# A change to a kernel

A Trainium2 kernel in Tile. Each change is traced through the code before it is run; then its result is given, and at the end why.

## The reference

~~~python
import numpy as np
import jax
import jax.numpy as jnp
def _softmax(x, axis=-1):
    return jax.nn.softmax(x, axis=axis)
def _gelu(x):
    return jax.nn.gelu(x, approximate=True)
def _silu(x):
    return jax.nn.silu(x)
def _sigmoid(x):
    return jax.nn.sigmoid(x)
def _layernorm(x, axis=-1, eps=1e-5):
    m = jnp.mean(x, axis=axis, keepdims=True)
    v = jnp.var(x, axis=axis, keepdims=True)
    return (x - m) / jnp.sqrt(v + eps)
def _scatter_add(tgt, idx, src, axis=0):
    return tgt.at[idx].add(src)
def _segment_sum(src, seg, n):
    return jax.ops.segment_sum(src, seg, n)
kernel_name = 'mk_adj_resnorm_d2_adj_128_096363'
def setup_inputs(seed: int = 0):
    np.random.seed(seed)
    _w = jnp.asarray
    def _rec_inputs():
        import jax
        import jax.numpy as jnp
        _gk = jax.random.key(seed)
        x = -6.503e-05 + 0.07158 * jax.random.normal(jax.random.fold_in(_gk, 1), (2708, 128), jnp.float32)
        _w = (1.0 + jnp.arange(2708, dtype=jnp.float32)) ** -0.5
        _w = _w / _w.mean()
        _pij = jnp.clip(0.0014771 * _w[:, None] * _w[None, :], 0.0, 1.0)
        _a = jax.random.uniform(jax.random.fold_in(_gk, 2), (2708, 2708)) < _pij
        _a = jnp.logical_or(_a, jnp.eye(2708, dtype=bool))
        _af = _a.astype(jnp.float32)
        _af = _af / jnp.maximum(_af.sum(-1, keepdims=True), 1.0)
        adj = _af
        return x, adj
    x, adj = _rec_inputs()
    def _L0_gnn_setup():
        import jax, jax.numpy as jnp
        import numpy as np
        EPS = 1e-05
        MIN_NORM = 1e-15
        def _norm(x):
            return jnp.maximum(jnp.linalg.norm(x, axis=-1, keepdims=True), MIN_NORM)
        def _artanh(x):
            return jnp.arctanh(jnp.clip(x, -1.0 + EPS, 1.0 - EPS))
        def expmap0(u):
            un = _norm(u)
            return jnp.tanh(un) * u / un
        def logmap0(y):
            yn = _norm(y)
            return _artanh(yn) * y / yn
        def mobius_matvec(W, x):
            mx = x @ W
            xn = _norm(x)
            mxn = _norm(mx)
            res = jnp.tanh(mxn / xn * _artanh(xn)) * mx / mxn
            zero = jnp.all(mx == 0.0, axis=-1, keepdims=True)
            return jnp.where(zero, 0.0, res)
        def mobius_scalar_mul(r, x):
            xn = _norm(x)
            return jnp.tanh(r * _artanh(xn)) * x / xn
        def _clamp_abs(x, eps=1e-10):
            return jnp.where(x >= 0.0, jnp.maximum(x, eps), jnp.minimum(x, -eps))
        key = jax.random.key(seed)
        k1, k2, k3 = jax.random.split(key, 3)
        N, D_IN, D_OUT = (8192, 128, 128)
        AVG_DEG = 64.0
        v = 0.1 * jax.random.normal(k1, (N, D_IN), dtype=jnp.float32)
        X = expmap0(v)
        mask = (jax.random.uniform(k2, (N, N)) < AVG_DEG / N).astype(jnp.float32)
        mask = mask + jnp.eye(N, dtype=jnp.float32)
        A_hat = mask / mask.sum(-1, keepdims=True)
        W = jax.random.uniform(k3, (D_IN, D_OUT), dtype=jnp.float32)
        return {'X': X, 'A_hat': A_hat, 'W': W}
    _L0_gnn_all = _L0_gnn_setup()
    _L0_gnn_in = {k: v for k, v in _L0_gnn_all.items() if k in ('W', )}
    del _L0_gnn_all
    def _L1_gnn_setup():
        import jax, jax.numpy as jnp
        import numpy as np
        LN_EPS = 1e-05
        key = jax.random.key(seed)
        ks = jax.random.split(key, 6)
        N, D = (1024, 128)
        return {'node_feats': jax.random.normal(ks[0], (N, D), dtype=jnp.float32), 'adj': jax.random.uniform(ks[1], (N, N), dtype=jnp.float32), 'msg_w': jax.random.normal(ks[2], (D, 2 * D), dtype=jnp.float32) * 0.05, 'msg_b': jax.random.normal(ks[3], (D,), dtype=jnp.float32) * 0.05, 'upd_w': jax.random.normal(ks[4], (D, 2 * D), dtype=jnp.float32) * 0.05, 'upd_b': jax.random.normal(ks[5], (D,), dtype=jnp.float32) * 0.05, 'ln_w': jnp.ones((D,), dtype=jnp.float32), 'ln_b': jnp.zeros((D,), dtype=jnp.float32)}
    _L1_gnn_all = _L1_gnn_setup()
    _L1_gnn_in = {k: v for k, v in _L1_gnn_all.items() if k in ('msg_w', 'msg_b', 'upd_w', 'upd_b', 'ln_w', 'ln_b', )}
    del _L1_gnn_all
    return {
        "x": x,
        "adj": adj,
        "L0_gnn_W": _L0_gnn_in["W"],
        "L1_gnn_msg_w": _L1_gnn_in["msg_w"],
        "L1_gnn_msg_b": _L1_gnn_in["msg_b"],
        "L1_gnn_upd_w": _L1_gnn_in["upd_w"],
        "L1_gnn_upd_b": _L1_gnn_in["upd_b"],
        "L1_gnn_ln_w": _L1_gnn_in["ln_w"],
        "L1_gnn_ln_b": _L1_gnn_in["ln_b"],
    }
def reference(x, adj, L0_gnn_W, L1_gnn_msg_w, L1_gnn_msg_b, L1_gnn_upd_w, L1_gnn_upd_b, L1_gnn_ln_w, L1_gnn_ln_b):
    import jax
    import jax.numpy as jnp
    def _L0_gnn_ref(X, A_hat, W):
        import jax, jax.numpy as jnp
        import numpy as np
        EPS = 1e-05
        MIN_NORM = 1e-15
        def _norm(x):
            return jnp.maximum(jnp.linalg.norm(x, axis=-1, keepdims=True), MIN_NORM)
        def _artanh(x):
            return jnp.arctanh(jnp.clip(x, -1.0 + EPS, 1.0 - EPS))
        def expmap0(u):
            un = _norm(u)
            return jnp.tanh(un) * u / un
        def logmap0(y):
            yn = _norm(y)
            return _artanh(yn) * y / yn
        def mobius_matvec(W, x):
            mx = x @ W
            xn = _norm(x)
            mxn = _norm(mx)
            res = jnp.tanh(mxn / xn * _artanh(xn)) * mx / mxn
            zero = jnp.all(mx == 0.0, axis=-1, keepdims=True)
            return jnp.where(zero, 0.0, res)
        def mobius_scalar_mul(r, x):
            xn = _norm(x)
            return jnp.tanh(r * _artanh(xn)) * x / xn
        def _clamp_abs(x, eps=1e-10):
            return jnp.where(x >= 0.0, jnp.maximum(x, eps), jnp.minimum(x, -eps))
        XW = mobius_matvec(W, X)
        sq = jnp.sum(XW * XW, axis=-1, keepdims=True)
        gamma = 2.0 / jnp.maximum(1.0 - sq, EPS)
        nominator = A_hat @ (gamma * XW)
        denominator = _clamp_abs(A_hat @ (gamma - 1.0))
        two_mean = nominator / denominator
        m = mobius_scalar_mul(0.5, two_mean)
        r = A_hat.sum(-1, keepdims=True)
        AXW = mobius_scalar_mul(r, m)
        return expmap0(jax.nn.relu(logmap0(AXW)))
    def _L1_gnn_ref(node_feats, adj, msg_w, msg_b, upd_w, upd_b, ln_w, ln_b):
        import jax, jax.numpy as jnp
        import numpy as np
        LN_EPS = 1e-05
        D = node_feats.shape[-1]
        s = node_feats @ msg_w[:, :D].T
        d = node_feats @ msg_w[:, D:].T
        messages = jax.nn.gelu(s[:, None, :] + d[None, :, :] + msg_b, approximate=False)
        aggregated = jnp.einsum('ijd,ij->id', messages, adj)
        combined = jnp.concatenate([node_feats, aggregated], axis=-1)
        new_feats = combined @ upd_w.T + upd_b
        h = jax.nn.gelu(new_feats, approximate=False) + node_feats
        mu = jnp.mean(h, axis=-1, keepdims=True)
        var = jnp.var(h, axis=-1, keepdims=True)
        return (h - mu) / jnp.sqrt(var + LN_EPS) * ln_w + ln_b
    x = _layernorm(x + _L0_gnn_ref(x, adj, L0_gnn_W), axis=-1)
    x = _layernorm(x + _L1_gnn_ref(x, adj, L1_gnn_msg_w, L1_gnn_msg_b, L1_gnn_upd_w, L1_gnn_upd_b, L1_gnn_ln_w, L1_gnn_ln_b), axis=-1)
    return x
~~~

## The kernel

This version passes the check below. Parts that the changes do not touch are left out, as marked.

~~~python
from contextlib import ExitStack
import numpy as np
import concourse.bass as bass
import concourse.tile as tile
from concourse import mybir
from concourse.masks import make_identity
from concourse._compat import with_exitstack
F32 = mybir.dt.float32
U32 = mybir.dt.uint32
BF16 = mybir.dt.bfloat16
I32 = mybir.dt.int32
AF = mybir.ActivationFunctionType
OP = mybir.AluOpType
AX = mybir.AxisListType
P = 128
BALL_EPS = 1e-5
MIN_NORM = 1e-15
DEN_EPS = 1e-10
LN_EPS = 1e-5
MAGIC = 1597463007.0
FAR = 6.103033
BREAKS = (11, 18)
CHUNKS = [(0, 16), (16, 22)]
GROUPS = [(0, 8), (8, 6), (14, 4), (18, 2), (20, 2)]
EARLY = 8
SPLIT = 16
RING = 7
def group_of(b):
    if b == 0:
        return [
            [(0, 1, 8), (1, 2, 8)],
            [(2, 4, 8), (4, 6, 4), (6, 8, 4)],
            [(8, 10, 4), (10, 12, 4), (12, 14, 4), (14, 16, 4)],
            [(16, 19, 4), (19, 22, 4)],
        ]
    s = [4, 2, 2, 1] if b == 1 else [2, 1, 1, 1] if b < 9 else [1] * 4
    return [[(0, 4, s[0]), (4, 8, s[1]), (8, 16, s[2]), (16, 22, s[3])]]
TILES = [6, 6, 5, 3, 8, 7, 5, 5, 4, 4, 4, 4, 4, 3, 3, 4, 3, 3, 3, 3, 3, 3, 3, 2, 1]
LATE = [0, 0, 0, 3, 2, 3, 2, 2, 1, 1, 2, 2, 2, 1, 1, 2, 1, 1, 2, 1, 2, 2, 2, 1, 1]
SPAN = 8192.0
def lists():
    out, t, c = [], 0, 0
    for b in range(22):
        for groups in group_of(b):
            n, late = TILES[len(out)], LATE[len(out)]
            wa = 8 * sum(g[2] for g in groups if g[0] < SPLIT)
            wb = 8 * sum(g[2] for g in groups if g[0] >= SPLIT)
            wa, wb = wa + 8 * (wa > 0), wb + 8 * (wb > 0)
            out.append((b, groups, c, wa, wb, t, n, late))
            t += n
            c += wa + wb
    return out, t, c
# ... lines 53 to 63 left out
):
    nc = tc.nc
    N, D = adj.shape[0], P
    assert N % 2 == 0
    NB = (N + P - 1) // P
    NP = NB * P
    rows = [min(P, N - b * P) for b in range(NB)]
    full = NB if rows[-1] == P else NB - 1
    LISTS, NT, NC = lists()
    CMAX = max(v[3] + v[4] for v in LISTS)
    NL = len(LISTS)
    TMAX = max(TILES)
    const = ctx.enter_context(tc.tile_pool(name="const", bufs=1))
    big = ctx.enter_context(tc.tile_pool(name="big", bufs=1))
    sc = ctx.enter_context(tc.tile_pool(name="sc", bufs=1))
    ps = ctx.enter_context(tc.tile_pool(name="ps", bufs=2, space=bass.MemoryType.PSUM))
    pk = const.tile([P, pack.shape[1]], F32, name="pk")
    nc.scalar.dma_start(pk, pack)
    w0_sb, wT, rowvec, o = pk[:, :D], pk[:, D : 5 * D].rearrange("p (i d) -> p i d", d=D), {}, 5 * D
    for name in ("ub", "lw", "lb", "mbr"):
        rowvec[name] = pk[:, o : o + D]
        o += D
    mb, dg = pk[:, o : o + 1], pk[:, o + 1 : o + 1 + NB]
    xT = big.tile([P, NP], F32, name="xT")
    x_sb = big.tile([P, NB, D], F32, name="x_sb")
    for q, (to, of) in enumerate(((xT, x_t), (x_sb.rearrange("p b d -> p (b d)"), x_nm))):
# ... lines 90 to 92 left out
    ident = const.tile([P, P], F32, name="ident")
    make_identity(nc, ident)
    ones = const.tile([P, P], F32, name="ones")
    nc.gpsimd.memset(ones, 1.0)
    nhalf = const.tile([P, 1], F32, name="nhalf")
    nc.gpsimd.memset(nhalf, -0.5)
    ones_b = const.tile([P, P], BF16, name="ones_b")
    nc.gpsimd.memset(ones_b, 1.0)
    tri = const.tile([P, P], BF16, name="tri")
    nc.gpsimd.affine_select(
        tri, ones_b, pattern=[[1, P]], compare_op=OP.is_gt, fill=0.0, base=0, channel_multiplier=-1
    )
    loose = dict(allow_small_or_imprecise_dtypes=True)
    iota = const.tile([P, TMAX * P], F32, name="iota")
    nc.gpsimd.iota(iota, pattern=[[1, TMAX * P]], base=0, channel_multiplier=0, **loose)
    iotaN = const.tile([P, P], F32, name="iotaN")
    nc.gpsimd.tensor_scalar(iotaN, iota[:, :P], float(N), 1.0, op0=OP.mult, op1=OP.add)
    nc.gpsimd.tensor_scalar_add(iota, iota, 0.5)
    place = const.tile([P, TMAX], F32, name="place")
    nc.gpsimd.iota(place, pattern=[[P, TMAX]], base=1, channel_multiplier=1, **loose)
    nc.gpsimd.tensor_scalar(place, place, SPAN, float(SPLIT * P), op0=OP.mult, op1=OP.add)
    zs = []
    for i in range(2):
        z = const.tile([P, CMAX + 1], F32, name=f"z{i}")
        nc.gpsimd.iota(z[:, 0:1], pattern=[[0, 1]], base=0, channel_multiplier=1, **loose)
        nc.gpsimd.tensor_scalar(z[:, 0:1], z[:, 0:1], float(N), 1.0, op0=OP.mult, op1=OP.add)
        zs.append(z)
    key = const.tile([P, SPLIT], I32, name="key")
    nc.gpsimd.iota(key, pattern=[[-1, SPLIT]], base=127 + 23, channel_multiplier=0)
    nc.vector.tensor_scalar(key, key, 23, None, op0=OP.logical_shift_left)
    kd = const.tile([P, SPLIT, P], BF16, name="kd")
    nc.gpsimd.affine_select(
        kd,
        key.bitcast(F32).unsqueeze(2).to_broadcast([P, SPLIT, P]),
        pattern=[[0, SPLIT], [-1, P]],
        compare_op=OP.is_equal,
        fill=0.0,
        base=0,
        channel_multiplier=1,
    )
    mrow = const.tile([1, 4, P], BF16, name="mrow")
    nc.gpsimd.iota(mrow, pattern=[[0, 4], [-1, P]], base=P, channel_multiplier=0, **loose)
    R = big.tile([P, NT, P], F32, name="R")
    J = const.tile([P, NT], U32, name="J")
    V = const.tile([P, NT], F32, name="V")
    rid = const.tile([P, NT], F32, name="rid")
    top = const.tile([P, NC], F32, name="top")
    limit = const.tile([P, NT], F32, name="limit")
    nc.gpsimd.memset(limit, N - 1.0)
    for _, _, _, wa, wb, t0, n, late in LISTS:
        if n > late:
            nc.gpsimd.memset(limit[:, t0 : t0 + n - late], SPLIT * P - 1.0)
    deg = const.tile([P, NL, 3], F32, name="deg")
    nc.gpsimd.memset(deg, 0.0)
    oe = const.tile([P, NL, 2], F32, name="oe")
    signs = const.tile([P, NB], F32, name="signs")
    poss = const.tile([P, NL], F32, name="poss")
    cap = const.tile([P, NL], F32, name="cap")
    least = const.tile([P, NL], F32, name="least")
    for l, (_, _, _, wa, wb, _, n, late) in enumerate(LISTS):
        nc.gpsimd.memset(cap[:, l : l + 1], float(n * P))
        nc.gpsimd.memset(least[:, l : l + 1], float((n - late) * P if wa and wb else 0))
    of_block = {b: [l for l, v in enumerate(LISTS) if v[0] == b] for b in range(NB)}
    def gather(o, src, at):
        nc.gpsimd.indirect_dma_start(
            out=o, out_offset=None, in_=src, in_offset=bass.IndirectOffsetOnAxis(ap=at, axis=0)
        )
    mx = big.tile([P, NB, D], F32, name="mx")
    y = big.tile([P, NB, D + 2], F32, name="y")
    nom = big.tile([P, NB, D + 2], F32, name="nom")
    def bank(name, bufs=2):
        return ps.tile([P, 512], F32, name=name, bufs=bufs)
    def flat(t):
        return t.rearrange("p b d -> p (b d)")
    def wide(t, n):
        return t.unsqueeze(1).to_broadcast([P, n, D])
    count = [0]
    def cols(n):
        count[0] += 1
        return sc.tile([P, n], F32, name=f"c{count[0]}")
    def rsqrt(v, n, pool=None):
        if pool is None:
            h, t, o = cols(n).bitcast(I32), cols(n), cols(n)
        else:
            h = pool.tile([P, n], I32, name="rh")
            t = pool.tile([P, n], F32, name="rt")
            o = pool.tile([P, n], F32, name="ro")
        nc.vector.tensor_scalar(h, v.bitcast(I32), 1, None, op0=OP.arith_shift_right)
        nc.vector.tensor_scalar(o.bitcast(I32), h, -1.0, MAGIC, op0=OP.mult, op1=OP.add)
        for _ in range(3):
            nc.vector.tensor_mul(t, o, o)
            nc.vector.scalar_tensor_tensor(t, t, -0.5, v, op0=OP.mult, op1=OP.mult)
            nc.vector.scalar_tensor_tensor(o, t, 1.5, o, op0=OP.add, op1=OP.mult)
        return o
    def root(ss, n):
        a, o = cols(n), cols(n)
        nc.vector.tensor_scalar_max(a, ss, MIN_NORM * MIN_NORM)
        q = rsqrt(a, n)
        nc.vector.tensor_mul(o, a, q)
        return o, q
    def artanh(v, n):
# ... lines 194 to 207 left out
        return p
    def touch(func, after):
        nc.scalar.activation(cols(1), after[:, 0:1], func)
    stream = ctx.enter_context(tc.tile_pool(name="stream", bufs=2))
    small = ctx.enter_context(tc.tile_pool(name="small", bufs=2))
    edge = ctx.enter_context(tc.tile_pool(name="edge", bufs=2))
    fin = ctx.enter_context(tc.tile_pool(name="fin", bufs=2))
    ss_x, ss_m = cols(NB), cols(NB)
    touch(AF.Ln, ones)
    quads = [(g, min(4, NB - g)) for g in range(0, NB, 4)]
    for g, n in quads:
        mp = bank("kx")
# ... lines 220 to 222 left out
        setup = nc.scalar.copy(flat(mx[:, g : g + n, :]), mp[:, : n * P])
        t = small.tile([P, 4, D], F32, name="work", bufs=3)
        nc.vector.tensor_mul(t[:, :n, :], mx[:, g : g + n, :], mx[:, g : g + n, :])
        nc.vector.tensor_reduce(ss_m[:, g : g + n], t[:, :n, :], axis=AX.X, op=OP.add)
    for b in range(NB):
        t = small.tile([P, D], F32, name="junk")
        setup = nc.scalar.activation(t, x_sb[:, b, :], AF.Square, accum_out=ss_x[:, b : b + 1])
# ... lines 230 to 246 left out
    nc.vector.memset(y[:, :, D + 1 : D + 2], 1.0)
    nc.vector.tensor_scalar(y[:, :, D], v, 2.0, -1.0, op0=OP.mult, op1=OP.add)
    for g, n in quads:
        nc.vector.tensor_mul(
            y[:, g : g + n, :D], mx[:, g : g + n, :], c[:, g : g + n].unsqueeze(2).to_broadcast([P, n, D])
        )
    ss, ssp = cols(NB), cols(NB)
    def layer0(b):
        aT = stream.tile([P, NB, P], F32, name="aT")
        nc.sync.dma_start(aT, adj_t[b])
        sgn = stream.tile([P, NB, P], BF16, name="sgn", bufs=1)
        nc.scalar.activation(sgn, aT, AF.Sign, accum_out=signs[:, b : b + 1])
        op = bank("mp")
        for j in range(NB):
            if j in BREAKS:
                yield
            nc.tensor.matmul(
                op[:, : D + 2], lhsT=aT[:, j, :], rhs=y[:, j, :], start=(j == 0), stop=(j == NB - 1)
            )
        nc.vector.scalar_tensor_tensor(
            nom[:, b, :], y[:, b, :], dg[:, b : b + 1], op[:, : D + 2], op0=OP.mult, op1=OP.add
        )
        v, t = nom[:, b, :D], small.tile([P, D], F32, name="junk")
        nc.scalar.activation(t, v, AF.Square, accum_out=ss[:, b : b + 1])
        t = small.tile([P, D], F32, name="junk_p", bufs=1)
        nc.vector.scalar_tensor_tensor(
            t, v, 0.0, v, op0=OP.max, op1=OP.mult, accum_out=ssp[:, b : b + 1]
        )
        yield sgn
    def keys(l, sgn):
        b, groups, c0, wa, wb, *_ = LISTS[l]
        w = len(groups) * P
        kp = bank("kx")
        nc.tensor.matmul(
            kp[:, :w], lhsT=ones_b[0:1, :], rhs=mrow.rearrange("p g m -> p (g m)")[:, :w], start=True, stop=False
        )
        for i, (j0, j1, _) in enumerate(groups):
            for j in range(j0, j1):
                q = j if j0 < SPLIT else j - SPLIT + 10
                nc.tensor.matmul(
                    kp[:, i * P : (i + 1) * P], lhsT=sgn[:, j, :], rhs=kd[:, q, :], start=False,
                    stop=(i == len(groups) - 1 and j == j1 - 1),
                )
        c = c0 + 8 * (wa > 0)
        for i, (_, _, S) in enumerate(groups):
            seg = kp[:, i * P : (i + 1) * P].rearrange("p (m s) -> p s m", s=S)
            for s in range(S):
                nc.vector.max(top[:, c : c + 8], seg[:, s, :])
                c += 8
        t = small.tile([P, 4 * P], BF16, name="junk_s", bufs=1)
        nc.scalar.activation(t[:, :w], kp[:, :w], AF.Sign, accum_out=poss[:, l : l + 1])
    EXP = 0x7F800000
    def extract(l):
        b, groups, c0, wa, wb, t0, n, late = LISTS[l]
        C = wa + wb
        def tmp(name, dt=F32, w=CMAX):
            return small.tile([P, w], dt, name=name)[:, :C]
# ... lines 304 to 306 left out
        nc.vector.tensor_scalar(
            lead.bitcast(I32)[:, u0:u1], tk.bitcast(I32)[:, u0:u1], EXP, None, op0=OP.bitwise_and
        )
        nc.vector.tensor_tensor(rest[:, u0:u1], tk[:, u0:u1], lead[:, u0:u1], op=OP.subtract)
        if wa:
            nc.vector.max(tk[:, 0:8], rest[:, 8:wa])
# ... lines 313 to 315 left out
        parts = [(k, s) for k, s in ((0, slice(0, wa)), (1, slice(wa, C))) if s.stop > s.start]
# ... lines 317 to 320 left out
        whole = tmp("whole", I32)
        nc.scalar.copy(whole, tk)
        op = bank("sel", 1)
        db = small.tile([P, 3], BF16, name="db")
# ... lines 325 to 328 left out
        mid = small.tile([P, 2], F32, name="mid")
        nc.vector.scalar_tensor_tensor(mid, op[:, 0:2], -2.0, deg[:, l, 1:3], op0=OP.mult, op1=OP.subtract)
        for k, _ in parts:
            first = n - late if k and wa else 0
            dl = deg[:, l, k + 1 : k + 2]
            for k0 in range(first, n, 4):
                k1 = min(n, k0 + 4)
                r0 = small.tile([P, 4 * P], F32, name="work", bufs=3)[:, : (k1 - k0) * P]
# ... lines 337 to 343 left out
        scan, code = tmp("scan"), tmp("code")
        bits, low = tmp("bits", I32), tmp("low", I32)
        nc.vector.tensor_scalar(
            bits, tk.bitcast(I32), 16, 0x7F80, op0=OP.logical_shift_right, op1=OP.bitwise_and
        )
        nc.vector.tensor_scalar(low, whole, 255, None, op0=OP.bitwise_and)
        for k, s in parts:
            nc.vector.tensor_tensor_scan(scan[:, s], m[:, s], m[:, s], oe[:, l, k : k + 1], op0=OP.add, op1=OP.max)
            nc.vector.scalar_tensor_tensor(
                code[:, s], bits[:, s], 17281.0 + 768 * k, low[:, s], op0=OP.subtract, op1=OP.add
            )
        z = zs[l % 2][:, : C + 1]
        nc.vector.scalar_tensor_tensor(z[:, 1:], scan, SPAN, code, op0=OP.mult, op1=OP.add)
        F = small.tile([P, TMAX], U32, name="F", bufs=3)
        step = 512 // (C + 1)
        for k0 in range(0, n, step):
            k1 = min(n, k0 + step)
            w = k1 - k0
            t = slice(t0 + k0, t0 + k1)
# ... lines 363 to 365 left out
            dist = small.tile([P, 512], F32, name="work", bufs=3)[:, : w * C].rearrange("p (t c) -> p t c", t=w)
# ... lines 367 to 370 left out
            near = small.tile([P, TMAX], F32, name="near")[:, :w]
            nc.vector.tensor_reduce(near, dist, axis=AX.X, op=OP.min, apply_absolute_value=True)
            nc.vector.scalar_tensor_tensor(J[:, t], near, -1.0, limit[:, t], op0=OP.add, op1=OP.min)
            nc.vector.scalar_tensor_tensor(
                F[:, k0:k1], J[:, t], float(b * P * N - 1), rid[:, t], op0=OP.add, op1=OP.add
            )
        for t in range(t0, t0 + n):
            gather(V[:, t : t + 1], adj.rearrange("i (j o) -> (i j) o", o=1), F[:, t - t0 : t - t0 + 1])
    x1, x1T = x_sb, xT
    s_nm = mx
    def layer0_end(b0, b1):
        n = b1 - b0
        sb = slice(b0, b1)
        den, r = nom[:, sb, D], nom[:, sb, D + 1]
        di, t, v, e, f = (cols(n) for _ in range(5))
        nc.vector.tensor_scalar_max(di, den, DEN_EPS)
        nc.vector.tensor_scalar_min(t, den, -DEN_EPS)
# ... lines 388 to 407 left out
        nc.vector.tensor_mul(w, w, t)
        un, uq = root(w, n)
        nc.scalar.activation(f, un, AF.Tanh)
        nc.vector.tensor_mul(f, f, uq)
        nc.vector.tensor_mul(f, f, e)
        if b1 < NB:
            touch(AF.Ln, un)
        yield
        st, mv = sc.tile([P, n, 6], F32, name=f"st{b0}"), sc.tile([P, n, 2], F32, name=f"mv{b0}")
        parts = [(g, min(4, b1 - g)) for g in range(b0, b1, 4)]
        for g, gn in parts:
            tm = nom[:, g : g + gn, :D]
            for k in range(gn):
                nc.scalar.activation(nom[:, g + k, :D], nom[:, g + k, :D], AF.Relu, scale=f[:, g + k - b0 : g + k - b0 + 1])
            nc.vector.tensor_add(tm, tm, x_sb[:, g : g + gn, :])
            for k in range(gn):
# ... lines 424 to 429 left out
        for g, gn in parts:
# ... lines 431 to 438 left out
            dt = edge.tile([P, 4, D], F32, name="dt", bufs=1)
            for k0 in range(0, gn, 2):
                n2 = min(2, gn - k0)
                sd = bank("X")
                for k in range(n2):
                    i = slice((g + k0 + k) * P, (g + k0 + k + 1) * P)
                    nc.tensor.matmul(
                        sd[:, 2 * k * D : 2 * (k + 1) * D], lhsT=x1T[:, i], rhs=flat(wT[:, 0:2, :]), start=True, stop=True
                    )
                sd = sd.rearrange("p (b h d) -> p h b d", h=2, d=D)[:, :, :n2, :]
                last["ACT"] = nc.scalar.copy(dt[:, k0 : k0 + n2, :], sd[:, 1])
                i = slice(g + k0, g + k0 + n2)
                nc.vector.tensor_add(s_nm[:, i, :], sd[:, 0], wide(rowvec["mbr"], n2))
            nc.sync.dma_start(
                table[g * P : (g + gn) * P, :].rearrange("(b p) d -> p b d", p=P), dt[:, :gn, :]
            )
            last["DVE"] = nc.vector.tensor_add(nom[:, g : g + gn, :D], s_nm[:, g : g + gn, :], dt[:, :gn, :])
    last = {}
    ends, found, placed = [], [], []
    with tc.issue_after(setup.ins):
        for b in range(NB):
            work = layer0(b)
            next(work)
            for x in placed:
                next(x, None)
            placed = []
            next(work)
            for x in found:
                next(x)
            placed, found = found, []
            sgn = next(work)
            for l in of_block[b]:
                keys(l, sgn)
                found.append(extract(l))
            if b == 0 or b == NB - 1:
                for x in found:
                    next(x)
                    next(x, None)
                for x in placed:
                    next(x, None)
                found, placed = [], []
            for e in ends:
                next(e, None)
            for b0, b1 in CHUNKS:
                if b == b1 - 1 and b1 < NB:
                    ends.append(layer0_end(b0, b1))
                    next(ends[-1])
    for e in ends:
        for _ in e:
            pass
    with tc.high_priority():
        for _ in layer0_end(*CHUNKS[-1]):
            pass
    gd = nom
    for ins in last.values():
        ctx.enter_context(tc.issue_after(ins.ins))
    for g, n in quads:
        nc.scalar.activation(gd[:, g : g + n, :D], gd[:, g : g + n, :D], AF.Gelu)
        for k in range(n):
            nc.scalar.mul(gd[:, g + k, :D], gd[:, g + k, :D], dg[:, g + k : g + k + 1])
    xlb = y
    for g, n in quads:
        nc.vector.tensor_add(xlb[:, g : g + n, :D], x1[:, g : g + n, :], wide(rowvec["lb"], n))
    def moments(v, st, mv, ks, k0=0):
        for k in ks:
            nc.vector.bn_stats(st[:, k - k0, :], v[:, k, :])
            nc.vector.bn_aggr(mv[:, k, :], st[:, k - k0, :])
    def inverse_root(ve, n, pool, last):
        if not last:
            return rsqrt(ve, n, pool)
        o = pool.tile([P, n], F32, name="ro")
        nc.gpsimd.tensor_tensor(o, ve, nhalf[:, 0:1].to_broadcast([P, n]), op=OP.pow)
        return o
    def update(h, k, b, ags):
        up = bank("sel", 1)
        s = slice(b * P, (b + 1) * P)
        nc.tensor.matmul(up[:, :D], lhsT=x1T[:, s], rhs=wT[:, 2, :], start=True, stop=False)
        for ag in ags:
            nc.tensor.matmul(up[:, :D], lhsT=ag, rhs=wT[:, 3, :], start=False, stop=False)
        nc.tensor.matmul(up[:, :D], lhsT=ones[0:1, :], rhs=rowvec["ub"][0:1, :], start=False, stop=True)
        nc.scalar.activation(h[:, k, :], up[:, :D], AF.Gelu)
    def finish(h, b0, n, pool, last):
        mv = mvs.pop(b0)
        ve = pool.tile([P, n], F32, name="ve1")
# ... lines 523 to 525 left out
        st = pool.tile([P, n, 6], F32, name="st1")
        mw = pool.tile([P, n, 2], F32, name="mv1")
# ... lines 528 to 534 left out
        ve = pool.tile([P, n], F32, name="ve1")
# ... lines 536 to 538 left out
        if not last:
            nb = pool.tile([P, n], F32, name="nb")
# ... lines 541 to 550 left out
    def first(h, b0, n, pool, k):
        if k == 0:
            mvs[b0] = pool.tile([P, n, 2], F32, name="mv0")
        st = pool.tile([P, 1, 6], F32, name="st0")
        nc.vector.tensor_add(h[:, k, :], h[:, k, :], x1[:, b0 + k, :])
        moments(h, st, mvs[b0], [k], k)
    def node(h, k, b, b0, n, ag, more, pool):
        agT = edge.tile([P, P], F32, name="agT")
        nc.scalar.copy(agT, ag[:, :P])
        yield
        update(h, k, b, [agT, *more])
        yield
        first(h, b0, n, pool, k)
        if k == n - 1:
            yield
            yield from finish(h, b0, n, pool, last=(b == NB - 1))
    queue = []
    def step():
        for g in list(queue):
            if next(g, queue) is queue:
                queue.remove(g)
    def ring(w):
        return edge.tile([P, 4, P], F32, name="dd", bufs=RING)[:, :w, :]
    def messages(b, ag, tiles, first, final, bins, room=ring):
        for q, k0 in enumerate(range(0, len(tiles), 4)):
            ts = tiles[k0 : k0 + 4]
            w = len(ts)
            dd = room(w)
            X = bank(bins[q % len(bins)]).rearrange("p (t d) -> p t d", d=D)[:, :w, :]
            rv = edge.tile([P, 4, P], F32, name="rv", bufs=3)
            for k, t in enumerate(ts):
                gather(dd[:, k, :], table[: SPLIT * P] if t in soon else table, J[:, t : t + 1])
                nc.tensor.matmul(X[:, k, :], lhsT=R[:, t, :], rhs=s_nm[:, b, :], start=True, stop=True)
                nc.vector.tensor_scalar(
                    rv[:, k, :], iotaN, rid[:, t : t + 1], V[:, t : t + 1], op0=OP.is_equal, op1=OP.mult
                )
            nc.vector.tensor_tensor(dd, X, dd, op=OP.add)
            nc.scalar.activation(dd, dd, AF.Gelu)
            for k in range(w):
                nc.tensor.matmul(
                    ag[:, :P],
                    lhsT=dd[:, k, :],
                    rhs=rv[:, k, :],
                    start=(first and k0 == 0 and k == 0),
                    stop=(final and k0 + k == len(tiles) - 1),
                )
            step()
    def own(b, ag):
        nc.tensor.matmul(ag[:, :P], lhsT=gd[:, b, :D], rhs=ident, start=True, stop=False)
    early, late, soon = {}, {}, set()
    for b in range(NB):
        spans = [(t0, t0 + n - lt, t0 + n) for l in of_block[b] for *_, t0, n, lt in [LISTS[l]]]
        early[b] = [t for a, e, _ in spans for t in range(a, e)]
        late[b] = [t for _, e, z in spans for t in range(e, z)]
        soon.update(early[b])
    slab, quads_in = stream.tile([P, NB, P], F32, name="aT"), [0, 0]
    def roomy(w):
        quads_in[0] += 1
        if quads_in[0] <= RING:
            return ring(w)
        quads_in[1] += w
        return slab[:, quads_in[1] - w : quads_in[1], :]
    for b in range(EARLY):
        ag = bank("ag", 1)
        own(b, ag)
        messages(b, ag, early[b], False, True, ["X"], roomy)
        nc.scalar.copy(gd[:, b, :D], ag[:, :P])
    for g0, gn in GROUPS:
        h = gd[:, g0 : g0 + gn, :D]
        for b in range(g0, g0 + gn):
            ag = bank("mp")
            if b < EARLY:
                messages(b, ag, late[b], True, True, ["X", "kx"])
            else:
                own(b, ag)
                messages(b, ag, early[b] + late[b], False, True, ["X", "kx"])
            queue.append(node(h, b - g0, b, g0, gn, ag, [gd[:, b, :D]] if b < EARLY else [], fin))
    while queue:
        step()
    bad = sc.tile([P, NL], F32, name="bad")
    nc.vector.tensor_add(bad, oe[:, :, 1], deg[:, :, 2])
    nc.vector.tensor_tensor(bad, bad, cap, op=OP.is_gt)
    low_ = sc.tile([P, NL], F32, name="low_")
    nc.vector.tensor_tensor(low_, oe[:, :, 1], least, op=OP.is_lt)
    nc.vector.tensor_add(bad, bad, low_)
    runs = []
# ... lines 637 to 643 left out
        for c0, _, wa, wb, k in runs
        for s in ([slice(0, 8)] if wa else []) + ([slice(wa + wb - 8, wa + wb)] if wb else [])
    ]
    bad1 = sc.tile([P, len(seconds) + 2], F32, name="bad1")
    for i, v in enumerate(seconds):
        k = v.shape[1]
        f = small.tile([P, NL, 8], F32, name="bits3")[:, :k, :]
        nc.vector.tensor_scalar(f.bitcast(I32), v.bitcast(I32), EXP, None, op0=OP.bitwise_and)
# ... lines 652 to 658 left out
    flags = sc.tile([P, 2], F32, name="flags")
# ... lines 660 to 664 left out
    cnt = sc.tile([P, 2], F32, name="cnt")
# ... lines 666 to 670 left out
    tot = sc.tile([P, 4], F32, name="tot")
# ... lines 672 to 675 left out
    flag = sc.tile([P, 1], I32, name="flag")
    nc.vector.tensor_copy(flag, tot[:, 0:1])
    dense = nc.values_load(flag[0:1, 0:1], min_val=0, max_val=2 * P + 1)
    with tc.If(dense > 0):
        with tc.tile_pool(name="dn", bufs=1) as dn:
            room = R.rearrange("p t i -> p (t i)")
            dT, sT, agT, row = (room[:, k * NP : (k + 1) * NP] for k in range(4))
            ge = flat(mx)
            nc.vector.memset(agT, 0.0)
            for c0 in range(0, NP, 512):
                c1_ = min(NP, c0 + 512)
                dp = bank("mp")
                nc.tensor.matmul(dp[:, : c1_ - c0], lhsT=wT[:, 1, :], rhs=x1T[:, c0:c1_], start=True, stop=True)
                nc.vector.tensor_copy(dT[:, c0:c1_], dp[:, : c1_ - c0])
                sp = bank("kx")
                nc.tensor.matmul(sp[:, : c1_ - c0], lhsT=wT[:, 0, :], rhs=x1T[:, c0:c1_], start=True, stop=True)
                nc.vector.tensor_scalar_add(sT[:, c0:c1_], sp[:, : c1_ - c0], mb)
            with tc.For_i(0, N, 1) as i:
                nc.sync.dma_start(row[:, :N], adj[bass.ds(i, 1), :].to_broadcast([P, N]))
                nc.scalar.activation(ge[:, :N], dT[:, :N], AF.Gelu, bias=sT[:, bass.ds(i, 1)])
                nc.vector.tensor_mul(ge[:, :N], ge[:, :N], row[:, :N])
                nc.vector.tensor_reduce(agT[:, bass.ds(i, 1)], ge[:, :N], axis=AX.X, op=OP.add)
            for b in range(NB):
                h = dn.tile([P, 1, D], F32, name="h")
# ... lines 700 to 703 left out
_INS = [
# ... lines 705 to 714 left out
def by_partition(a, w):
    n = a.shape[0]
    nb = (n + P - 1) // P
    whole = np.zeros((nb * P, w), a.dtype)
    whole[:n] = a.reshape(n, w)
    return whole.reshape(nb, P, w).transpose(1, 0, 2).reshape(P, nb * w)
# ... lines 721 to 723 left out
    whole = np.zeros((nb * P, nb * P), adj.dtype)
# ... lines 725 to 729 left out
    parts = [w0] + [w[:, h * P : (h + 1) * P].T for w in (msg_w, upd_w) for h in (0, 1)]
# ... lines 731 to 738 left out
def kernel(**inputs):
# ... lines 740 to 746 left out
    def put(name, a):
        a = _np.ascontiguousarray(a)
        arrays[f"in_{name}_dram"] = a
        return nc.dram_tensor(f"in_{name}_dram", a.shape, _mybir.dt.from_np(a.dtype), kind="ExternalInput").ap()
# ... lines 751 to 754 left out
    table = nc.dram_tensor("table_dram", (-(-shape[0] // P) * P, P), F32, kind="Internal").ap()
    out = nc.dram_tensor("out_0_dram", shape, _mybir.dt.from_np(_np.dtype("float32")), kind="ExternalOutput").ap()
# ... lines 757 to 767 left out
~~~

## The check

Each version is built for the chip and then run in the instruction-level simulator with its race detector on. The run must end, and the outputs must be finite and agree with the reference within bounds. A version can fail by a data race, a semaphore race, a deadlock, NaN or inf, wrong values, a read of memory that it has not written, or a refusal by the build. The simulator fills memory that was never written with NaN and refuses most reads of bytes that still belong to an earlier tile. Tile gives a tile its slot at its first write; tiles of one tag take their slots in the order in which the code first writes them, while other ready work may be reordered; a deadlock over slots is found when the kernel is built.

## Change 1, to the kernel above

~~~diff
--- before.py
+++ after.py
@@ -20,10 +20,11 @@
 MAGIC = 1597463007.0
 FAR = 6.103033
 BREAKS = (11, 18)
-CHUNKS = [(0, 16), (16, 22)]
+CHUNKS = [(0, 10), (10, 17), (17, 22)]
 GROUPS = [(0, 8), (8, 6), (14, 4), (18, 2), (20, 2)]
 EARLY = 8
-SPLIT = 16
+FETCH = 14
+SPLIT, BITS = 10, 16
 RING = 7
 def group_of(b):
     if b == 0:
@@ -34,9 +35,9 @@
             [(16, 19, 4), (19, 22, 4)],
         ]
     s = [4, 2, 2, 1] if b == 1 else [2, 1, 1, 1] if b < 9 else [1] * 4
-    return [[(0, 4, s[0]), (4, 8, s[1]), (8, 16, s[2]), (16, 22, s[3])]]
+    return [[(0, 4, s[0]), (4, 10, s[1]), (10, 16, s[2]), (16, 22, s[3])]]
 TILES = [6, 6, 5, 3, 8, 7, 5, 5, 4, 4, 4, 4, 4, 3, 3, 4, 3, 3, 3, 3, 3, 3, 3, 2, 1]
-LATE = [0, 0, 0, 3, 2, 3, 2, 2, 1, 1, 2, 2, 2, 1, 1, 2, 1, 1, 2, 1, 2, 2, 2, 1, 1]
+LATE = [0, 0, 4, 3, 3, 3, 2, 2, 2, 2, 2, 2, 2, 1, 2, 2, 2, 2, 2, 2, 2, 2, 2, 1, 1]
 SPAN = 8192.0
 def lists():
     out, t, c = [], 0, 0
@@ -110,21 +111,21 @@
     nc.gpsimd.tensor_scalar_add(iota, iota, 0.5)
     place = const.tile([P, TMAX], F32, name="place")
     nc.gpsimd.iota(place, pattern=[[P, TMAX]], base=1, channel_multiplier=1, **loose)
-    nc.gpsimd.tensor_scalar(place, place, SPAN, float(SPLIT * P), op0=OP.mult, op1=OP.add)
+    nc.gpsimd.tensor_scalar(place, place, SPAN, float(BITS * P), op0=OP.mult, op1=OP.add)
     zs = []
     for i in range(2):
         z = const.tile([P, CMAX + 1], F32, name=f"z{i}")
         nc.gpsimd.iota(z[:, 0:1], pattern=[[0, 1]], base=0, channel_multiplier=1, **loose)
         nc.gpsimd.tensor_scalar(z[:, 0:1], z[:, 0:1], float(N), 1.0, op0=OP.mult, op1=OP.add)
         zs.append(z)
-    key = const.tile([P, SPLIT], I32, name="key")
-    nc.gpsimd.iota(key, pattern=[[-1, SPLIT]], base=127 + 23, channel_multiplier=0)
+    key = const.tile([P, BITS], I32, name="key")
+    nc.gpsimd.iota(key, pattern=[[-1, BITS]], base=127 + 23, channel_multiplier=0)
     nc.vector.tensor_scalar(key, key, 23, None, op0=OP.logical_shift_left)
-    kd = const.tile([P, SPLIT, P], BF16, name="kd")
+    kd = const.tile([P, BITS, P], BF16, name="kd")
     nc.gpsimd.affine_select(
         kd,
-        key.bitcast(F32).unsqueeze(2).to_broadcast([P, SPLIT, P]),
-        pattern=[[0, SPLIT], [-1, P]],
+        key.bitcast(F32).unsqueeze(2).to_broadcast([P, BITS, P]),
+        pattern=[[0, BITS], [-1, P]],
         compare_op=OP.is_equal,
         fill=0.0,
         base=0,
@@ -169,7 +170,7 @@
     count = [0]
     def cols(n):
         count[0] += 1
-        return sc.tile([P, n], F32, name=f"c{count[0]}")
+        return sc.tile([P, NB], F32, name=f"c{count[0]}")[:, :n]
     def rsqrt(v, n, pool=None):
         if pool is None:
             h, t, o = cols(n).bitcast(I32), cols(n), cols(n)
@@ -250,19 +251,21 @@
         nc.vector.tensor_mul(
             y[:, g : g + n, :D], mx[:, g : g + n, :], c[:, g : g + n].unsqueeze(2).to_broadcast([P, n, D])
         )
-    ss, ssp = cols(NB), cols(NB)
+    ss, ssp = (sc.tile([P, NB], F32, name=name) for name in ("ss", "ssp"))
+    products = []
     def layer0(b):
         aT = stream.tile([P, NB, P], F32, name="aT")
         nc.sync.dma_start(aT, adj_t[b])
         sgn = stream.tile([P, NB, P], BF16, name="sgn", bufs=1)
         nc.scalar.activation(sgn, aT, AF.Sign, accum_out=signs[:, b : b + 1])
-        op = bank("mp")
+        op = bank("mp", 3)
         for j in range(NB):
             if j in BREAKS:
                 yield
-            nc.tensor.matmul(
+            p = nc.tensor.matmul(
                 op[:, : D + 2], lhsT=aT[:, j, :], rhs=y[:, j, :], start=(j == 0), stop=(j == NB - 1)
             )
+        products.append(p)
         nc.vector.scalar_tensor_tensor(
             nom[:, b, :], y[:, b, :], dg[:, b : b + 1], op[:, : D + 2], op0=OP.mult, op1=OP.add
         )
@@ -282,7 +285,7 @@
         )
         for i, (j0, j1, _) in enumerate(groups):
             for j in range(j0, j1):
-                q = j if j0 < SPLIT else j - SPLIT + 10
+                q = j if j0 < SPLIT else j - NB + BITS
                 nc.tensor.matmul(
                     kp[:, i * P : (i + 1) * P], lhsT=sgn[:, j, :], rhs=kd[:, q, :], start=False,
                     stop=(i == len(groups) - 1 and j == j1 - 1),
@@ -300,7 +303,7 @@
         b, groups, c0, wa, wb, t0, n, late = LISTS[l]
         C = wa + wb
         def tmp(name, dt=F32, w=CMAX):
-            return small.tile([P, w], dt, name=name)[:, :C]
+            return small.tile([P, w], dt, name=name, bufs=2 if name in ("m", "whole") else 1)[:, :C]
         tk = top[:, c0 : c0 + C]
         u0, u1 = 8 * (wa > 0), C - 8 * (wb > 0)
         lead, rest = tmp("lead"), tmp("rest")
@@ -350,7 +353,7 @@
         for k, s in parts:
             nc.vector.tensor_tensor_scan(scan[:, s], m[:, s], m[:, s], oe[:, l, k : k + 1], op0=OP.add, op1=OP.max)
             nc.vector.scalar_tensor_tensor(
-                code[:, s], bits[:, s], 17281.0 + 768 * k, low[:, s], op0=OP.subtract, op1=OP.add
+                code[:, s], bits[:, s], 17281.0 + P * (NB - BITS) * k, low[:, s], op0=OP.subtract, op1=OP.add
             )
         z = zs[l % 2][:, : C + 1]
         nc.vector.scalar_tensor_tensor(z[:, 1:], scan, SPAN, code, op0=OP.mult, op1=OP.add)
@@ -376,11 +379,13 @@
             )
         for t in range(t0, t0 + n):
             gather(V[:, t : t + 1], adj.rearrange("i (j o) -> (i j) o", o=1), F[:, t - t0 : t - t0 + 1])
-    x1, x1T = x_sb, xT
+    x1, x1T, gd = x_sb, xT, nom
     s_nm = mx
     def layer0_end(b0, b1):
         n = b1 - b0
         sb = slice(b0, b1)
+        count[0] = 0
+        touch(AF.Ln, ones)
         den, r = nom[:, sb, D], nom[:, sb, D + 1]
         di, t, v, e, f = (cols(n) for _ in range(5))
         nc.vector.tensor_scalar_max(di, den, DEN_EPS)
@@ -410,8 +415,6 @@
         nc.scalar.activation(f, un, AF.Tanh)
         nc.vector.tensor_mul(f, f, uq)
         nc.vector.tensor_mul(f, f, e)
-        if b1 < NB:
-            touch(AF.Ln, un)
         yield
         st, mv = sc.tile([P, n, 6], F32, name=f"st{b0}"), sc.tile([P, n, 2], F32, name=f"mv{b0}")
         parts = [(g, min(4, b1 - g)) for g in range(b0, b1, 4)]
@@ -446,59 +449,18 @@
                         sd[:, 2 * k * D : 2 * (k + 1) * D], lhsT=x1T[:, i], rhs=flat(wT[:, 0:2, :]), start=True, stop=True
                     )
                 sd = sd.rearrange("p (b h d) -> p h b d", h=2, d=D)[:, :, :n2, :]
-                last["ACT"] = nc.scalar.copy(dt[:, k0 : k0 + n2, :], sd[:, 1])
+                nc.scalar.copy(dt[:, k0 : k0 + n2, :], sd[:, 1])
                 i = slice(g + k0, g + k0 + n2)
                 nc.vector.tensor_add(s_nm[:, i, :], sd[:, 0], wide(rowvec["mbr"], n2))
             nc.sync.dma_start(
                 table[g * P : (g + gn) * P, :].rearrange("(b p) d -> p b d", p=P), dt[:, :gn, :]
             )
-            last["DVE"] = nc.vector.tensor_add(nom[:, g : g + gn, :D], s_nm[:, g : g + gn, :], dt[:, :gn, :])
-    last = {}
-    ends, found, placed = [], [], []
-    with tc.issue_after(setup.ins):
-        for b in range(NB):
-            work = layer0(b)
-            next(work)
-            for x in placed:
-                next(x, None)
-            placed = []
-            next(work)
-            for x in found:
-                next(x)
-            placed, found = found, []
-            sgn = next(work)
-            for l in of_block[b]:
-                keys(l, sgn)
-                found.append(extract(l))
-            if b == 0 or b == NB - 1:
-                for x in found:
-                    next(x)
-                    next(x, None)
-                for x in placed:
-                    next(x, None)
-                found, placed = [], []
-            for e in ends:
-                next(e, None)
-            for b0, b1 in CHUNKS:
-                if b == b1 - 1 and b1 < NB:
-                    ends.append(layer0_end(b0, b1))
-                    next(ends[-1])
-    for e in ends:
-        for _ in e:
-            pass
-    with tc.high_priority():
-        for _ in layer0_end(*CHUNKS[-1]):
-            pass
-    gd = nom
-    for ins in last.values():
-        ctx.enter_context(tc.issue_after(ins.ins))
-    for g, n in quads:
-        nc.scalar.activation(gd[:, g : g + n, :D], gd[:, g : g + n, :D], AF.Gelu)
-        for k in range(n):
-            nc.scalar.mul(gd[:, g + k, :D], gd[:, g + k, :D], dg[:, g + k : g + k + 1])
+            nc.vector.tensor_add(gd[:, g : g + gn, :D], s_nm[:, g : g + gn, :], dt[:, :gn, :])
+            nc.scalar.activation(gd[:, g : g + gn, :D], gd[:, g : g + gn, :D], AF.Gelu)
+            for k in range(g, g + gn):
+                nc.scalar.mul(gd[:, k, :D], gd[:, k, :D], dg[:, k : k + 1])
+            yield
     xlb = y
-    for g, n in quads:
-        nc.vector.tensor_add(xlb[:, g : g + n, :D], x1[:, g : g + n, :], wide(rowvec["lb"], n))
     def moments(v, st, mv, ks, k0=0):
         for k in ks:
             nc.vector.bn_stats(st[:, k - k0, :], v[:, k, :])
@@ -554,9 +516,9 @@
         st = pool.tile([P, 1, 6], F32, name="st0")
         nc.vector.tensor_add(h[:, k, :], h[:, k, :], x1[:, b0 + k, :])
         moments(h, st, mvs[b0], [k], k)
-    def node(h, k, b, b0, n, ag, more, pool):
+    def node(h, k, b, b0, n, more, pool=fin):
         agT = edge.tile([P, P], F32, name="agT")
-        nc.scalar.copy(agT, ag[:, :P])
+        nc.scalar.copy(agT, sums.pop(b)[:, :P])
         yield
         update(h, k, b, [agT, *more])
         yield
@@ -569,32 +531,6 @@
         for g in list(queue):
             if next(g, queue) is queue:
                 queue.remove(g)
-    def ring(w):
-        return edge.tile([P, 4, P], F32, name="dd", bufs=RING)[:, :w, :]
-    def messages(b, ag, tiles, first, final, bins, room=ring):
-        for q, k0 in enumerate(range(0, len(tiles), 4)):
-            ts = tiles[k0 : k0 + 4]
-            w = len(ts)
-            dd = room(w)
-            X = bank(bins[q % len(bins)]).rearrange("p (t d) -> p t d", d=D)[:, :w, :]
-            rv = edge.tile([P, 4, P], F32, name="rv", bufs=3)
-            for k, t in enumerate(ts):
-                gather(dd[:, k, :], table[: SPLIT * P] if t in soon else table, J[:, t : t + 1])
-                nc.tensor.matmul(X[:, k, :], lhsT=R[:, t, :], rhs=s_nm[:, b, :], start=True, stop=True)
-                nc.vector.tensor_scalar(
-                    rv[:, k, :], iotaN, rid[:, t : t + 1], V[:, t : t + 1], op0=OP.is_equal, op1=OP.mult
-                )
-            nc.vector.tensor_tensor(dd, X, dd, op=OP.add)
-            nc.scalar.activation(dd, dd, AF.Gelu)
-            for k in range(w):
-                nc.tensor.matmul(
-                    ag[:, :P],
-                    lhsT=dd[:, k, :],
-                    rhs=rv[:, k, :],
-                    start=(first and k0 == 0 and k == 0),
-                    stop=(final and k0 + k == len(tiles) - 1),
-                )
-            step()
     def own(b, ag):
         nc.tensor.matmul(ag[:, :P], lhsT=gd[:, b, :D], rhs=ident, start=True, stop=False)
     early, late, soon = {}, {}, set()
@@ -603,28 +539,96 @@
         early[b] = [t for a, e, _ in spans for t in range(a, e)]
         late[b] = [t for _, e, z in spans for t in range(e, z)]
         soon.update(early[b])
-    slab, quads_in = stream.tile([P, NB, P], F32, name="aT"), [0, 0]
-    def roomy(w):
-        quads_in[0] += 1
-        if quads_in[0] <= RING:
-            return ring(w)
-        quads_in[1] += w
-        return slab[:, quads_in[1] - w : quads_in[1], :]
-    for b in range(EARLY):
-        ag = bank("ag", 1)
-        own(b, ag)
-        messages(b, ag, early[b], False, True, ["X"], roomy)
-        nc.scalar.copy(gd[:, b, :D], ag[:, :P])
-    for g0, gn in GROUPS:
-        h = gd[:, g0 : g0 + gn, :D]
-        for b in range(g0, g0 + gn):
-            ag = bank("mp")
-            if b < EARLY:
-                messages(b, ag, late[b], True, True, ["X", "kx"])
-            else:
-                own(b, ag)
-                messages(b, ag, early[b] + late[b], False, True, ["X", "kx"])
-            queue.append(node(h, b - g0, b, g0, gn, ag, [gd[:, b, :D]] if b < EARLY else [], fin))
+    def fours(parts, before):
+        v = [(b, t, t == ts[0], t == ts[-1], before) for b, ts in parts for t in ts]
+        return [v[k : k + 4] for k in range(0, len(v), 4)]
+    work = fours([(b, early[b]) for b in range(EARLY)], True)
+    ahead = len(work)
+    work += fours([(b, late[b] if b < EARLY else early[b] + late[b]) for b in range(NB)], False)
+    rooms, sums = [], {}
+    done = [0]
+    group = {b: (g0, gn) for g0, gn in GROUPS for b in range(g0, g0 + gn)}
+    def fetch():
+        if len(rooms) < len(work):
+            dd = edge.tile([P, 4, P], F32, name="dd", bufs=RING)
+            for k, (_, t, *_) in enumerate(work[len(rooms)]):
+                gather(dd[:, k, :], table[: SPLIT * P] if t in soon else table, J[:, t : t + 1])
+            rooms.append(dd)
+    def messages():
+        q, ts = done[0], work[done[0]]
+        done[0] += 1
+        w = len(ts)
+        dd = rooms[q][:, :w, :]
+        X = bank("kx" if q >= ahead and q % 2 else "X").rearrange("p (t d) -> p t d", d=D)[:, :w, :]
+        rv = edge.tile([P, 4, P], F32, name="rv", bufs=3)
+        for k, (b, t, *_) in enumerate(ts):
+            nc.tensor.matmul(X[:, k, :], lhsT=R[:, t, :], rhs=s_nm[:, b, :], start=True, stop=True)
+            nc.vector.tensor_scalar(
+                rv[:, k, :], iotaN, rid[:, t : t + 1], V[:, t : t + 1], op0=OP.is_equal, op1=OP.mult
+            )
+        nc.vector.tensor_tensor(dd, X, dd, op=OP.add)
+        nc.scalar.activation(dd, dd, AF.Gelu)
+        for k, (b, t, first, final, before) in enumerate(ts):
+            mine = before or b >= EARLY
+            if first:
+                while len(sums) > 2:
+                    step()
+                sums[b] = bank("mp", 3)
+                if mine:
+                    own(b, sums[b])
+            nc.tensor.matmul(
+                sums[b][:, :P], lhsT=dd[:, k, :], rhs=rv[:, k, :], start=(first and not mine), stop=final
+            )
+            if final and before:
+                nc.scalar.copy(gd[:, b, :D], sums.pop(b)[:, :P])
+            elif final:
+                g0, gn = group[b]
+                queue.append(node(gd[:, g0 : g0 + gn, :D], b - g0, b, g0, gn, [gd[:, b, :D]] if b < EARLY else []))
+        fetch()
+        step()
+    ends, found, placed = [], [], []
+    with tc.issue_after(setup.ins):
+        for b in range(NB):
+            block = layer0(b)
+            next(block)
+            for x in placed:
+                next(x, None)
+            placed = []
+            next(block)
+            for x in found:
+                next(x)
+            placed, found = found, []
+            sgn = next(block)
+            for l in of_block[b]:
+                keys(l, sgn)
+                found.append(extract(l))
+            if b == 0 or b == NB - 1:
+                for x in found:
+                    next(x)
+                    next(x, None)
+                for x in placed:
+                    next(x, None)
+                found, placed = [], []
+            for e in ends:
+                next(e, None)
+                next(e, None)
+            if b >= FETCH:
+                fetch()
+            for b0, b1 in CHUNKS:
+                if b == b1 - 1 and b1 < NB:
+                    ends.append(layer0_end(b0, b1))
+                    next(ends[-1])
+    for e in ends:
+        for _ in e:
+            pass
+    for _ in layer0_end(*CHUNKS[-1]):
+        with tc.issue_after(products[-1].ins):
+            for _ in range(2):
+                messages()
+    for g, n in quads:
+        nc.vector.tensor_add(xlb[:, g : g + n, :D], x1[:, g : g + n, :], wide(rowvec["lb"], n))
+    while done[0] < len(work):
+        messages()
     while queue:
         step()
     bad = sc.tile([P, NL], F32, name="bad")
@@ -684,7 +688,7 @@
             nc.vector.memset(agT, 0.0)
             for c0 in range(0, NP, 512):
                 c1_ = min(NP, c0 + 512)
-                dp = bank("mp")
+                dp = bank("mp", 3)
                 nc.tensor.matmul(dp[:, : c1_ - c0], lhsT=wT[:, 1, :], rhs=x1T[:, c0:c1_], start=True, stop=True)
                 nc.vector.tensor_copy(dT[:, c0:c1_], dp[:, : c1_ - c0])
                 sp = bank("kx")
~~~

### Trace

1. The diff, in order.
   - Constants: CHUNKS (0,10),(10,17),(17,22); FETCH=14; SPLIT=10, BITS=16. `group_of` cuts at 10, and LATE changes.
   - `key`, `kd`: sized by BITS; `place`: offset by `BITS * P`.
   - `cols`: always [P, NB], sliced, under tag `c{count}`; `layer0_end` resets the count. `ss` and `ssp` get their own names.
   - `layer0`: "mp" with 3 banks, and `products`. `keys` and `code`: new offsets. `tmp`: mostly bufs=1.
   - `layer0_end`: leading touch, gd finished per part, one yield per part.
   - Ring, messages, slab and "ag" become `work`, `rooms`, `fetch()`, `messages()` and `sums`. The block loop moves below them and fetches from b=14.
   - `xlb` is written after the last chunk. The dense branch uses "mp" with 3.

2. PSUM. "kx" 2, "X" 2, "sel" 1 and "mp" 3 make 8 banks; "ag" is gone. Each tile is 512 fp32, one 2 KiB bank, so the eight banks are used exactly. The dense branch names "mp" and "kx" and adds none.

3. Key coding. `q = j - NB + BITS` is j-6: j=10 gives 4, j=15 gives 9, j=21 gives 15, all inside kd's 16. For j below 10, q=j. Decoding adds `P * (NB - BITS) * k` = 128*6 = 768, the old constant. `place` keeps 2048. The offsets agree.

4. List widths. List 2 of block 0 now has one group below SPLIT: wa = 32+8 = 40, wb = 96+8 = 104, C = 144. CMAX becomes 144 and z is 145 wide. step = 512//145 = 3, so dist takes 432 of 512 columns. It fits.

5. Can reused `c` tags clash? Setup values end before the first `layer0_end` body; `ss` and `ssp`, which outlive it, have other names. Chunk 0 starts at b=9. With parts (0,4),(4,4),(8,2) it needs four nexts and a final one, taken at b=10, b=11 and b=12. Chunk 1 starts at b=16 and is exhausted before the last chunk. Each reuse follows the older readers. Part of `artanh` and `layer0_end` is left out; nothing printed reads an old `c` tile late. `tk.bitcast(I32)` on a slice already occurs, so bitcasting the sliced result is an existing form.

6. `tmp` with bufs=1. `m` and `whole` cross extract yields and keep two buffers; the other printed names are written and read in one stage. `lead` and `rest` are written in the first stage; the left out lines of extract could read them, and they decide no printed crossing.

7. Does the ring lock up? Fetch runs at b=14..21, which is 8 calls against RING=7. Room 7's gather waits for the release of room 0, whose readers are in `messages()` call 0. That call needs R, V, J, s_nm[:, 0], an X bank and an mp bank, none of them made from room 7. Tag order holds and other ready work may pass, so no cycle closes here. The same holds at each later trip: fetch q+8 waits on room q+1, read by the next call.

8. Early rooms. For b=0 the counts n-late are 6, 6, 1, 0 = 13. Blocks 1..7 give 5, 4, 3, 3, 2, 2, 2. The sum is 34, so `ahead` = 9, rooms 0..8. They gather from `table[: SPLIT * P]`, rows 0..1279, written by chunk 0 and traced by b=11, before the first fetch at b=14. Those reads close.

9. Late rooms: are all table rows written before room 9 is fetched? After the block loop, rooms 0..7 exist. The last loop is `for _ in layer0_end(*CHUNKS[-1])` with two `messages()` per yield. The printed yield after `nc.vector.tensor_mul(f, f, e)` comes before the parts loop holding the table DMA. At that yield call 0 fetches room 8 and call 1 fetches room 9. Only chunks 0 and 1 have traced table writes, rows 0..2175. Rows 2176 and up, blocks 17..21, are not written. The additional yield in left out lines before that loop only makes the fetches earlier.

10. Which rows does room 9 touch? Its four tiles are the late ones of list 2, columns 8..15 for real edges, with `limit` = N-1 = 2707. J is `near - 1` clipped by `limit`. A position past the list's last edge lies at least about one SPAN, 8192, from any candidate and clips to 2707, in block 21. Room 9 holds the list's last tile, so unfilled positions are nearly certain. The distance lines are left out, but the clip and SPAN point this way. The argument does not need room 9 alone: call 2, after the second yield (part 17..20 and block 21 not written), fetches room 10, with the three late tiles of list 3, columns 16..21, whose real edges and padding can both name block 21. Row 2707 is still unwritten.

11. Could a dependency repair this? Dependencies come from the traced access history. The gather precedes the table writes in the trace, so the edge is write-after-read: the writes wait for the gather, fixing the wrong order. Does that edge deadlock? Part 17..20's table DMA waits for gather 9, which waits for room 2 to be released by call 2. Call 2 needs an X bank, and `dt` is free from chunk 1, so it runs. Part two's `dt` waits for part one's DMA, which then proceeds. Gather 11 waits on call 4, whose X follows part one's `sd`; that is reachable too. No cycle.

12. What happens to the bytes? Never-written `table_dram` holds NaN. It enters `dd`, then `nc.vector.tensor_tensor(dd, X, dd, op=OP.add)` and Gelu. A zero in `rv` does not mask it, since NaN times zero in the matmul remains NaN, and block 0's sums would carry it.

13. `xlb`. Eight calls (four yields) before its write process rooms 0..7, all below `ahead`, so no node or finish is queued yet. The move is harmless.

14. Weighing. Banks, coding, tags and the over-full ring close. The late gathers of rooms 9 and 10 ahead of the last chunk's table writes stay open on every schedule. The reader meets unwritten DRAM; the visible sign should be NaN on the way, with the unwritten-read label as the nearer alternative.

Verdict before the run: it produces NaN or inf (chance of passing: 10 in 100).

### Result

The version produced NaN or inf.

~~~text
NonfiniteError: table_dram has 10496 nan elements, 64.0625% of the runs that the gather moves
~~~

## Trying a fix

Steps 9, 10 and 12 found it: 10496 is 82 rows of 128 elements, and 82 of 128 is the message's 64.0625%, so one gather met `table_dram` rows without data, likely padding clipped to 2707. Late rooms must wait until all 22 blocks are stored.

~~~diff
--- before.py
+++ after.py
@@ -382,4 +382,5 @@
     x1, x1T, gd = x_sb, xT, nom
     s_nm = mx
+    stored = [0]
     def layer0_end(b0, b1):
         n = b1 - b0
@@ -456,4 +457,5 @@
                 table[g * P : (g + gn) * P, :].rearrange("(b p) d -> p b d", p=P), dt[:, :gn, :]
             )
+            stored[0] += gn
             nc.vector.tensor_add(gd[:, g : g + gn, :D], s_nm[:, g : g + gn, :], dt[:, :gn, :])
             nc.scalar.activation(gd[:, g : g + gn, :D], gd[:, g : g + gn, :D], AF.Gelu)
@@ -550,5 +552,5 @@
     group = {b: (g0, gn) for g0, gn in GROUPS for b in range(g0, g0 + gn)}
     def fetch():
-        if len(rooms) < len(work):
+        if len(rooms) < (len(work) if stored[0] == NB else ahead):
             dd = edge.tile([P, 4, P], F32, name="dd", bufs=RING)
             for k, (_, t, *_) in enumerate(work[len(rooms)]):
~~~

Calls 0 to 3 can add only room 8, an early one. `stored[0]` reaches 22 before the fourth yield, so call 6 fetches room 9 after the last table write. Before call 6 nine rooms exist, and from then on each call adds one until `work` is covered, so `rooms[q]` always exists, and the lead over the readers is shorter than before. No tile is added. What remains is a fault in values or a race that the NaN hid, in the new cuts or the left-out lines. Chance of passing: 77 in 100.

The patched version passed the check.

The pass confirms that holding the late rooms until `stored[0]` is 22 cures the fault, though the patched version was not run on a chip. Rooms 9 to 11 are no longer fetched ahead of the last chunk's table writes. Each later call fetches one room, so three rooms lie ahead after a call, where the failing version had eight. Extra `fetch()` calls after the last chunk could refill the ring. Padding as the source of the 82 rows stays likely, since the distance lines are left out.

## Why change 1 failed

The rule is Tile's: outside a loop and without a manual dependency, a read is ordered only behind writes that stand earlier in the trace, and a later write to the same rows is made to wait for it. Before the change, both `layer0_end` loops were exhausted before the first gather from `table`, so each gather stood behind every table write.

A chip would be harmed (not run). Unfilled positions may be masked if the stale bytes are finite, but room 10 holds list 3's late tiles for columns 16..21, gathered before block 21 is written, so real edges there can read stale rows.

The trace in hindsight. Step 9 decided it, and step 8's 34 early tiles and nine rooms hold on a recount, as do step 4's 144 columns and step 13's eight calls. Step 10's clip to row 2707 rested on left-out distance lines; the count in the message fits it without proving it. Step 12's path through Gelu and the matmul was not reached, since the message stops at the gather. The failing version was built and run, so step 11's question of a build deadlock is closed. Steps 5 and 6 leaned on left-out parts of `layer0_end` and extract, and the patched version's pass raises nothing against them.

To carry over. When indexed gathers are prefetched while the code that writes their table is still being traced, as here between the yields of a generator, count the fetches made at each point and compare every gather's possible rows, padding clips included, with the rows written in the trace by then.
